# A change to a kernel

A Trainium2 kernel in raw Bass. Each change is traced through the code before it is run; then its result is given, and at the end why.

## The inputs

From the reference program:

~~~python
kernel_name = 'mk_gnn_ffn_d2_gnn_r32_1cc710'
~~~

The reference program's inputs, by name, type and shape:

~~~text
x: float32 [3125, 256]
src: int32 [50000]
dst: int32 [50000]
edge_weight: float32 [50000]
L0_gnn_weight: float32 [256, 256]
L0_gnn_bias: float32 [256]
L0_ffn_W_gat: float32 [256, 16]
L0_ffn_att_src: float32 [4, 4]
L0_ffn_att_dst: float32 [4, 4]
L0_ffn_b_gat: float32 [16]
L0_ffn_ln_gamma: float32 [16]
L0_ffn_ln_beta: float32 [16]
L0_ffn_W1: float32 [4, 256, 512]
L0_ffn_b1: float32 [4, 512]
L0_ffn_W2: float32 [4, 512, 256]
L0_ffn_b2: float32 [4, 256]
L0_ffn_edge_index: int32 [2, 32768]
L1_gnn_W1: float32 [256, 256]
L1_gnn_as1: float32 [4, 64]
L1_gnn_ad1: float32 [4, 64]
L1_gnn_b1: float32 [256]
L1_gnn_W2: float32 [256, 256]
L1_gnn_as2: float32 [4, 64]
L1_gnn_ad2: float32 [4, 64]
L1_gnn_b2: float32 [256]
L1_gnn_WN: float32 [256, 256]
L1_gnn_asN: float32 [4, 64]
L1_gnn_adN: float32 [4, 64]
L1_gnn_bN: float32 [256]
L1_ffn_Wr: float32 [256, 8]
L1_ffn_br: float32 [8]
L1_ffn_W1: float32 [8, 256, 512]
L1_ffn_b1: float32 [8, 512]
L1_ffn_W2: float32 [8, 512, 256]
L1_ffn_b2: float32 [8, 256]
L1_ffn_gamma: float32 [256]
L1_ffn_beta: float32 [256]
~~~

## The kernel

This version passes the check below. Parts that the changes do not touch are left out, as marked.

~~~python
from contextlib import ExitStack
import concourse.bass as bass
from concourse import mybir
P = 128
N = 3125
D = 256
E = 50000
EG = 32768
NT = (N + P - 1) // P
LAST = N - (NT - 1) * P
F = 512
WORK = 17476
# ... lines 13 to 15 left out
GN = 5
HEADS = 4
QD = 4
GROUP = 24
DB = 32
STEP = 2.0 ** 50
NS = 4 * NT
# ... lines 23 to 41 left out
        self.eng, self.sem, self.n, self.base, self.i, self.per = eng, sem, 0, 0, None, 0
# ... lines 43 to 47 left out
    def next(self, ins):
        ins.then_inc(self.sem, 1)
        self.n += 1
        at = self.base + self.n
        self.eng.wait_ge(self.sem, at if self.i is None else self.i * self.per + at)
def setup(nc, block, m, x_in):
    made, zeroed, iotas = m.sem("const_made"), m.sem("x_zeroed"), m.sem("iota_made")
    steps, prefixed = m.sem("setup_steps"), m.sem("setup_prefixed")
    @block.gpsimd
    def _(pool):
        nc.gpsimd.memset(m.ident[:, :], 0.0).then_inc(made, 1)
        nc.gpsimd.memset(m.before[:, :], 1.0).then_inc(made, 1)
        nc.gpsimd.iota(m.iota_i[:, :], pattern=[[1, P]], base=0, channel_multiplier=0).then_inc(iotas, 1)
        nc.gpsimd.iota(m.iota_w[:, :], pattern=[[1, NCF]], base=0, channel_multiplier=0).then_inc(iotas, 1)
        nc.gpsimd.iota(m.pid_i[:, :], pattern=[[1, 2]], base=0, channel_multiplier=1).then_inc(iotas, 1)
        pool.wait_ge(made, 2)
        nc.gpsimd.affine_select(out=m.ident[:, :], in_=m.ident[:, :], compare_op=ALU.not_equal, fill=1.0, base=0,
                                pattern=[[-1, P]], channel_multiplier=1).then_inc(made, 1)
        nc.gpsimd.affine_select(out=m.before[:, :], in_=m.before[:, :], compare_op=ALU.is_gt, fill=0.0, base=0,
                                pattern=[[1, P]], channel_multiplier=-1).then_inc(made, 1)
# ... lines 68 to 88 left out
    def _(sp):
        sp.dma_start(m.x[:, 0:NT - 1, :], x_in[0:(NT - 1) * P, :].rearrange("(t p) d -> p t d", p=P)).then_inc(m.x_loaded, 16)
        sp.wait_ge(zeroed, 1)
        sp.dma_start(m.x[0:LAST, NT - 1, :], x_in[(NT - 1) * P:N, :]).then_inc(m.x_loaded, 16)
# ... lines 93 to 101 left out
        ins = nc.tensor.transpose(m.psum[1][0:n, k * P:(k + 1) * P], hi[:, at:at + n], m.ident[:, :])
# ... lines 103 to 122 left out
def rank_on_vector(nc, dve, m, chain, fc, groups, keyed, turned, hot, owned, ends, sums, counted, taken, hi, own, nchunk, cend, small, slots):
    blocks = rank_blocks(fc)
    width = len(blocks) * P
    keys = m.rank_keys[:, 0:width]
    ps_before, ps_total, ps_own = m.psum[0][:, 0:NT], m.psum[0][:, 64:64 + NT], m.psum[0][:, 128:128 + NT]
    total, add, total_i = small
# ... lines 129 to 135 left out
        ins = nc.vector.tensor_copy(keys[0:n, k * P:(k + 1) * P], m.psum[1][0:n, k * P:(k + 1) * P])
    chain.next(ins)
    for slot in slots:
        ins = nc.vector.memset(slot, 0.0)
# ... lines 140 to 164 left out
def place_edges(nc, block, m, name, x_in, key_in, val_in, w_in, rec_dram, record, row, bucket):
# ... lines 166 to 172 left out
    steps, spans, spanned, passed, brought = (m.sem(f"{name}_{s}") for s in ("steps", "spans", "spanned", "passed", "brought"))
    keyed, turned, hot, owned, ends, sums, counted, taken = (
# ... lines 175 to 178 left out
    own, total, nchunk, cend, add = (small[:, k, 0:NT] for k in range(5))
# ... lines 180 to 184 left out
    def _(sp):
        sp.wait_ge(cleared, 1)
        sp.dma_start(key[0:pf, :], key_in[0:pf * fc].rearrange("(p f) -> p f", f=fc)).then_inc(loaded, 16)
        sp.dma_start(key[pf:pf + 1, 0:rest], key_in[pf * fc:edges].rearrange("(p f) -> p f", f=rest)).then_inc(loaded, 16)
        sp.wait_ge(cleared, 2)
        for to, part in ((val, val_in), (w, w_in)):
            sp.dma_start(to[0:pf, :], part[0:pf * fc].rearrange("(p f) -> p f", f=fc)).then_inc(brought, 16)
            sp.dma_start(to[pf:pf + 1, 0:rest], part[pf * fc:edges].rearrange("(p f) -> p f", f=rest)).then_inc(brought, 16)
        sp.wait_ge(cleared, 3)
        for k in range(COPIES):
            sp.dma_start(rec_dram[k][0:dummy, :].rearrange("(p c) k -> p (c k)", p=P), m.empty).then_inc(rec_filled, 16)
    @block.vector
    def _(dve):
        nc.vector.memset(key, NT * P).then_inc(cleared, 1)
        nc.vector.memset(val, 0)
        nc.vector.memset(w, 0.0).then_inc(cleared, 1)
        nc.vector.memset(m.empty, 0.0).then_inc(cleared, 1)
    setup(nc, block, m, x_in)
    @block.sync
    def _(sp):
        sp.wait_ge(rec_filled, 16 * COPIES)
    @block.tensor
    def _(pe):
        rank_on_tensor(nc, pe, m, fc, 1, keyed, turned, hot, owned, ends, sums, counted, taken, hi, own)
        pe.wait_ge(spans, 1)
        nc.tensor.transpose(ps_span, span[:, 0, :], m.ident[:, :]).then_inc(spanned, 1)
        pe.wait_ge(passed, 1)
        nc.tensor.matmul(ps_bucket, m.ones[0:NT, :], past, start=True, stop=True).then_inc(counted, 1)
    @block.vector
    def _(dve):
        chain = Chain(dve, steps)
# ... lines 216 to 237 left out
def place_fine(nc, block, m, name, key_in, val_in, nch, record, bucket, own_hot, starts, trip_count):
# ... lines 239 to 242 left out
    steps, spans, spanned, hots, summed = (m.sem(f"{name}_{s}") for s in ("steps", "spans", "spanned", "hots", "summed"))
    keyed, turned_in, hot, owned, ends, sums, counted, taken = (
# ... lines 245 to 250 left out
    total, add = (small[:, 3 + k, 0:NT] for k in range(2))
# ... lines 252 to 254 left out
    turned = m.fine_turned[0:NS, :]
# ... lines 256 to 258 left out
    def _(sp):
        sp.wait_ge(cleared, 1)
        for to, part in ((key, key_in), (val, val_in)):
            sp.dma_start(to[0:pf, :], part[0:pf * fc].rearrange("(p f) -> p f", f=fc)).then_inc(loaded, 16)
            if rest:
                sp.dma_start(to[pf:pf + 1, 0:rest], part[pf * fc:edges].rearrange("(p f) -> p f", f=rest)).then_inc(loaded, 16)
    @block.tensor
    def _(pe):
        rank_on_tensor(nc, pe, m, fc, 4, keyed, turned_in, hot, owned, ends, sums, counted, taken, hi, own)
        pe.wait_ge(spans, 1)
        nc.tensor.transpose(ps_span[:, 0, :], span[:, 0, :], m.ident[:, :])
        nc.tensor.transpose(ps_span[:, 1, :], span[:, 1, :], m.ident[:, :]).then_inc(spanned, 1)
        pe.wait_ge(hots, 1)
        nc.tensor.matmul(ps_bucket, m.pid_wide[0:NS, :], own_hot, start=True, stop=True)
        nc.tensor.matmul(ps_start, m.ones[0:NS, :], start_hot, start=True, stop=True).then_inc(summed, 1)
    @block.vector
    def _(dve):
        chain = Chain(dve, steps)
# ... lines 277 to 312 left out
        dve.wait_ge(summed, 1)
# ... lines 314 to 319 left out
def permute_edges(nc, block, m, name, edges, nch, record, lows, rows):
    fc, ncol = columns_for(edges), nch
    built, scaled, moved, steps = (m.sem(f"{name}_{s}") for s in ("built", "scaled", "moved", "steps"))
# ... lines 323 to 327 left out
    def _(dve):
        chain = Chain(dve, steps)
        for f in range(fc):
            s = f % PERM
            if f >= PERM:
                dve.wait_ge(moved, f - PERM + 1)
# ... lines 334 to 340 left out
        dve.wait_ge(moved, fc)
# ... lines 342 to 348 left out
    def _(act):
        for f in range(fc):
            if scaled_by_act(f):
                s = f % PERM
                act.wait_ge(built, f + 1)
                nc.scalar.activation(row_hot[s][:, 0, :], m.perm_raw[s], ACT.Copy, scale=high[:, f:f + 1])
                nc.scalar.activation(row_hot[s][:, 1, :], m.perm_raw[s], ACT.Copy, scale=low[:, f:f + 1]).then_inc(scaled, 1)
    @block.tensor
    def _(pe):
        for f in range(fc):
            s = f % PERM
            if scaled_by_act(f):
                pe.wait_ge(scaled, scaled_until(f))
            else:
                pe.wait_ge(built, f + 1)
            for k in range(2):
                ins = nc.tensor.matmul(ps[k], row_hot[s][:, k, :], col_hot[s], start=f == 0, stop=f == fc - 1)
            ins.then_inc(moved, 1)
# ... lines 367 to 370 left out
    def _(pool):
        for f in range(fc):
            s = f % COPIES
            if f >= COPIES:
                pool.wait_ge(sent[s], 16 * (f // COPIES))
            nc.gpsimd.indirect_dma_start(
                out=rec_dram[s], out_offset=bass.IndirectOffsetOnAxis(ap=row[:, f:f + 1], axis=0),
                in_=record[:, f, :], in_offset=None).then_inc(sent[s], 16)
        for s in range(COPIES):
            pool.wait_ge(sent[s], 16 * (fc // COPIES))
def merge_edges(nc, block, m, name, edges, rec_dram, rec, index, ranked):
    ncol = NCS
    steps, back = m.sem(f"{name}_steps"), m.sem(f"{name}_back")
    parts = m.work[:, 0:COPIES * 3 * ncol].rearrange("p (k c) -> p k c", k=COPIES)
    @block.sync
    def _(sp):
        sp.wait_ge(ranked, 1)
        for k in range(COPIES):
            sp.wait_ge(m.scatter_sent[k], 16 * (columns_for(edges) // COPIES))
            sp.dma_start(parts[:, k, :], rec_dram[k][0:P * ncol, :].rearrange("(p c) k -> p (c k)", p=P)).then_inc(back, 16)
    @block.vector
    def _(dve):
        chain = Chain(dve, steps)
        dve.wait_ge(back, 16 * COPIES)
        nc.vector.tensor_tensor(parts[:, 0, :], parts[:, 0, :], parts[:, 1, :], ALU.add)
        chain.next(nc.vector.tensor_tensor(parts[:, 2, :], parts[:, 2, :], parts[:, 3, :], ALU.add))
        chain.next(nc.vector.tensor_copy(m.small[:, 0:1], m.ones[:, 0:1]))
        chain.next(nc.vector.tensor_tensor(rec, parts[:, 0, :], parts[:, 2, :], ALU.add))
        low = rec.rearrange("p (c k) -> p c k", k=3)[:, :, 0]
        nc.vector.tensor_copy(index, rec.rearrange("p (c k) -> p c k", k=3)[:, :, 1])
        chain.next(nc.vector.tensor_scalar(low, low, -1.0, None, ALU.add))
class Norm:
    def __init__(self, m, name, src, dst):
        self.summed, self.squared, self.filled, self.steps, self.done = (
            m.sem(f"{name}_{s}") for s in ("summed", "squared", "filled", "steps", "done"))
        self.mean, self.var, self.std = (m.stats[:, k, 0:NT] for k in range(3))
        self.m, self.src, self.dst = m, src, dst
    def sums(self, nc, chain, g):
        at = slice(g * GN, (g + 1) * GN)
        chain.next(nc.vector.tensor_reduce(self.mean[:, at], self.src[:, at, :], AX.X, ALU.add))
        nc.vector.tensor_scalar(self.mean[:, at], self.mean[:, at], -1.0 / D, None, ALU.mult).then_inc(self.summed, 1)
    def squares(self, nc, act, g):
        at = slice(g * GN, (g + 1) * GN)
        act.wait_ge(self.summed, g + 1)
        for t in range(g * GN, (g + 1) * GN):
            ins = nc.scalar.activation(self.m.squares[:, t % GN, :], self.src[:, t, :], ACT.Square, bias=self.mean[:, t:t + 1],
                                       accum_out=self.var[:, t:t + 1])
        ins.then_inc(self.filled, 1)
        act.wait_ge(self.filled, g + 1)
        nc.scalar.activation(self.std[:, at], self.var[:, at], ACT.Sqrt, scale=1.0 / D, bias=self.m.eps[:, 0:1]).then_inc(self.squared, 1)
    def scale(self, nc, dve, chain, g):
        at = slice(g * GN, (g + 1) * GN)
        dve.wait_ge(self.squared, g + 1)
        chain.next(nc.vector.reciprocal(self.std[:, at], self.std[:, at]))
        for t in range(g * GN, (g + 1) * GN):
            ins = nc.vector.tensor_scalar(self.dst[:, t, :], self.src[:, t, :], self.mean[:, t:t + 1], self.std[:, t:t + 1], ALU.add, ALU.mult)
        ins.then_inc(self.done, 1)
def norm_rows(nc, block, m, norm, loaded=None):
    groups = NT // GN
    @block.vector
    def _(dve):
        chain = Chain(dve, norm.steps)
        if loaded is not None:
            dve.wait_ge(loaded, 32)
        for g in range(groups):
            norm.sums(nc, chain, g)
        dve.wait_ge(norm.summed, groups)
        for g in range(groups):
            norm.scale(nc, dve, chain, g)
        dve.wait_ge(norm.done, groups)
    @block.scalar
# ... lines 442 to 448 stand in the diff
    hw = HEADS * w1
    rw = hw + HEADS if att else width
    loaded, folded, turned, copied, made, taken, stored, atted, at_taken, steps = (
        m.sem(f"{name}_{s}") for s in ("loaded", "folded", "turned", "copied", "made", "taken", "stored", "atted", "attaken", "steps"))
# ... lines 453 to 458 stand in the diff
        return [(src[DB * j:DB * (j + 1), GN * g:GN * (g + 1), h * dh:(h + 1) * dh],
                 of_group[DB * h:DB * (h + 1), :, :].rearrange("p (t j) w -> p t j w", j=4)[:, :, j, 0:dh]) for h in range(HEADS) for j in range(4)]
    TB = 3
    ps_t = [m.psum[j][:, 0:2 * P].rearrange("p (k n) -> p k n", k=2) for j in range(TB)]
    n_w = width + 2 * HEADS if att else width
# ... lines 464 to 473 left out
    def _(sp):
        sp.dma_start(wt[:, :, 0:width], w_in.rearrange("(k p) n -> p k n", p=P)).then_inc(loaded, 16)
        if att:
            sp.dma_start(m.att[:, 0, 0:width], att_src.rearrange("h c -> (h c)").partition_broadcast(P)).then_inc(loaded, 16)
            sp.dma_start(m.att[:, 1, 0:width], att_dst.rearrange("h c -> (h c)").partition_broadcast(P)).then_inc(loaded, 16)
        if bias_in is not None:
            sp.dma_start(m.bias[:, :], bias_in.partition_broadcast(P)).then_inc(loaded, 16)
        for t in range(NT):
            sp.wait_ge(taken, t + 1)
            sp.dma_start(table[t * P:(t + 1) * P, 0:rw], rows[:, t, 0:rw]).then_inc(stored, 16)
        n_stored = NT
        if att:
            sp.wait_ge(at_taken, (NT + 3) // 4)
            sp.dma_start(at_dram[:, :], m.at_rows[0:2 * HEADS, :]).then_inc(stored, 16)
# ... lines 488 to 490 left out
    def _(act):
        def keep_ends(g):
            last = min(4 * g + 4, NT)
# ... lines 494 to 500 stand in the diff
            if prior == 1:
                nc.scalar.activation(turned_tile(t), ps_t[t % TB], ACT.Relu).then_inc(copied, 1)
            else:
                nc.scalar.copy(turned_tile(t), ps_t[t % TB]).then_inc(copied, 1)
# ... lines 505 to 510 left out
    def _(pe):
        def turn(t):
            if t >= TB:
                pe.wait_ge(copied, t - TB + 1)
            if after is not None:
                pe.wait_ge(after, t // GN + 1)
            for k in range(2):
                ins = nc.tensor.transpose(ps_t[t % TB][:, k, :], src[:, t, k * P:(k + 1) * P], m.ident[:, :])
            ins.then_inc(turned, 1)
        def turn_ends(t):
# ... lines 521 to 523 left out
            nc.tensor.transpose(ps_a[t // 4 % 2][:, t % 4 * P:(t % 4 + 1) * P], rows[:, t, rows_ends], m.ident[:, :]).then_inc(atted, 1)
# ... lines 525 to 530 left out
        for t in range(NT):
            if t + 2 < NT:
                turn(t + 2)
            pe.wait_ge(copied, t + 1)
# ... lines 535 to 545 left out
    if prior is not None:
        @block.gpsimd
        def _(pool):
            for g in range(NT // GN):
                pool.wait_ge(scaled, g + 1)
                for out, part in places(g)[:POOLED]:
                    ins = nc.gpsimd.tensor_copy(out, part)
                ins.then_inc(moved, 1)
    @block.vector
    def _(dve):
        chain = Chain(dve, steps)
        def settle(g):
            of, tiles = slice(4 * GN * g, 4 * GN * (g + 1)), slice(GN * g, GN * (g + 1))
# ... lines 559 to 561 left out
            nc.vector.tensor_tensor(sums[:, of, 0:dh], sums[:, of, 0:dh], den.unsqueeze(2).to_broadcast([P, 4 * GN, dh]), ALU.mult).then_inc(scaled, 1)
            dve.wait_ge(scaled, g + 1)
# ... lines 564 to 566 left out
            dve.wait_ge(moved, g + 1)
            if prior == 0:
                nc.vector.scalar_tensor_tensor(src[:, tiles, :], src[:, tiles, :], 0.0, m.xn[:, tiles, :], ALU.max, ALU.add).then_inc(after, 1)
            else:
                dve.sem_inc(after, 1)
        def fold():
            prod = m.prod[:, :, 0:width]
            dve.wait_ge(loaded, 48 if bias_in is None else 64)
# ... lines 575 to 578 left out
        def take(t):
            dve.wait_ge(made, t + 1)
            if not att:
                nc.vector.tensor_copy(rows[:, t, 0:width], ps_h[t % TB]).then_inc(taken, 1)
                return
            heads = rows[:, t, 0:hw].rearrange("p (h w) -> p h w", h=HEADS)
            made_h = ps_h[t % TB][:, 0:width].rearrange("p (h c) -> p h c", h=HEADS)
            if bias_in is None:
                nc.vector.tensor_copy(heads[:, :, 0:dh], made_h)
            else:
                nc.vector.tensor_tensor(heads[:, :, 0:dh], made_h, m.bias[:, :].rearrange("p (h c) -> p h c", h=HEADS), ALU.add)
            nc.vector.tensor_copy(rows[:, t, rows_ends], ps_h[t % TB][:, width:n_w]).then_inc(taken, 1)
        def ones_for(tiles):
            nc.vector.memset(rows[:, tiles, 0:hw].rearrange("p t (h w) -> p t h w", h=HEADS)[:, :, :, dh], 1.0)
        if prior is None:
# ... lines 594 to 600 stand in the diff
            fold()
            settle(1)
            for g in range(NT // GN):
                ones_for(slice(GN * g, GN * (g + 1)))
# ... lines 605 to 608 left out
def sum_edges(nc, block, m, name, table, rec, index, bucket, bias_in, edges, nch, record, lows, sources):
    hot, summed, taken, biased, built, scaled, moved, steps, loaded = (
        m.sem(f"{name}_{s}") for s in ("hot", "summed", "taken", "biased", "built", "scaled", "moved", "steps", "loaded"))
# ... lines 612 to 624 left out
    def _(sp):
        sp.dma_start(m.bias[:, :], bias_in.partition_broadcast(P)).then_inc(loaded, 16)
    @block.vector
    def _(dve):
        def mark(c):
            if c >= PS:
                dve.wait_ge(summed, c - PS + 1)
            nc.vector.tensor_scalar(f.hot[c % PS][:, :], m.iota[:, :], part[:, c, 0:1], part[:, c, 2:3], ALU.is_equal, ALU.mult).then_inc(hot, 1)
        def take(c, b):
            dve.wait_ge(summed, c + 1)
# ... lines 635 to 637 left out
        def build(g):
            s = g % PERM
            if g >= PERM:
                dve.wait_ge(moved, g - PERM + 1)
            nc.vector.tensor_scalar(col_hot[s], m.iota_wide[:, 0:nch], to_col[:, g:g + 1], None, ALU.is_equal)
            nc.vector.tensor_scalar(m.perm_raw[s], m.iota_wide[:, 0:P], to_row[:, g:g + 1], None, ALU.is_equal).then_inc(built, 1)
        def unpack():
            chain = Chain(dve, steps)
            dve.wait_ge(moved, fc)
# ... lines 647 to 655 left out
        nc.vector.tensor_tensor(m.x[:, :, :], m.x[:, :, :], m.bias[:, :].unsqueeze(1).to_broadcast([P, NT, D]), ALU.add).then_inc(biased, 1)
# ... lines 657 to 670 left out
    def _(pool):
        for c in range(NCS):
            if c >= RS:
                pool.wait_ge(summed, c - RS + 1)
            nc.gpsimd.indirect_dma_start(
                out=f.rows[c % RS][:, :], out_offset=None, in_=table,
                in_offset=bass.IndirectOffsetOnAxis(ap=index[:, c:c + 1], axis=0)).then_inc(landed[c % RS], 16)
    @block.scalar
    def _(act):
        for g in range(fc):
            s = g % PERM
            act.wait_ge(built, g + 1)
            nc.scalar.activation(row_hot[s][:, 0, :], m.perm_raw[s], ACT.Copy, scale=high[:, g:g + 1])
            nc.scalar.activation(row_hot[s][:, 1, :], m.perm_raw[s], ACT.Copy, scale=low[:, g:g + 1]).then_inc(scaled, 1)
    @block.tensor
    def _(pe):
        def move(g):
            pe.wait_ge(scaled, g + 1)
            for k in range(2):
                ins = nc.tensor.matmul(ps_moved[k], row_hot[g % PERM][:, k, :], col_hot[g % PERM], start=g == 0, stop=g == fc - 1)
            ins.then_inc(moved, 1)
        for c in range(NCS):
# ... lines 693 to 696 left out
            nc.tensor.matmul(ps[c % PS], f.hot[c % PS][:, :], f.rows[c % RS][:, :], start=True, stop=True).then_inc(summed, 1)
            for g in range(due(c - behind), due(c - behind + 1)):
                move(g)
def attend_edges(nc, block, m, name, width, table, at_dram, nch, lows, rows_in, bucket, own_hot, starts, trip_count):
    dh = width // HEADS
# ... lines 702 to 705 left out
    s_ = lambda n: m.sem(f"{name}_{n}")
    passed, staged, fenced, masked, turned, reduced, lifted, leaked, top, exped, shrunk, turned2, evacd, summed, taken, steps, acc_in, at_in, tabled, ready = (
# ... lines 708 to 725 left out
    def _(sp):
        sp.dma_start(f.at[0:NS, :, :], at_dram.rearrange("q (s d) -> s q d", d=DB)).then_inc(at_in, 16)
        for h in range(HEADS):
            sp.dma_start(acc[DB * h:DB * (h + 1), :, :], table[:, h * w1:(h + 1) * w1].rearrange("(s d) c -> d s c", d=DB)).then_inc(acc_in, 16)
        sp.wait_ge(acc_in, 16 * HEADS)
    @block.gpsimd
    def _(pool):
# ... lines 733 to 742 left out
        trips = pool.value_load(trip_count, min_val=least, max_val=most)
# ... lines 744 to 749 left out
    def _(dve):
# ... lines 751 to 775 left out
        def body(q, k, turn, last=None):
# ... lines 777 to 802 left out
            dve.wait_ge(steps, q * 3 + 3)
# ... lines 804 to 814 left out
        trips = dve.value_load(trip_count, min_val=least, max_val=most)
# ... lines 816 to 829 left out
    def _(act):
# ... lines 831 to 852 left out
        def back(q, s):
            act.wait_ge(turned2, q * QD + QD)
            if not isinstance(q, int) or q >= 2:
                act.wait_ge(summed, q + (-1))
# ... lines 857 to 870 left out
        trips = act.value_load(trip_count, min_val=least, max_val=most)
# ... lines 872 to 879 left out
    def _(pe):
        def turn(q, s):
# ... lines 882 to 886 left out
            ins.then_inc(turned, 1)
        def turn_back(q, s):
            if not isinstance(q, int) or q >= 2:
                pe.wait_ge(evacd, q + (-1))
            for t in range(QD):
                pe.wait_ge(exped, q * QD + t + 1)
                nc.tensor.transpose(ps_p[s % 2][:, t * P:(t + 1) * P], f.pt[s % 2][:, t, :], m.ident[:, :]).then_inc(turned2, 1)
        def add_rows(q, s):
# ... lines 895 to 901 left out
            ins.then_inc(summed, 1)
# ... lines 903 to 911 left out
        trips = pe.value_load(trip_count, min_val=least, max_val=most)
# ... lines 913 to 918 left out
        for k in range(U):
            body(trips * U + (U + k), k, last=k)
def attended(nc, m, chain, width):
    dh = width // HEADS
    acc = m.acc[:, :, :].rearrange("p t d -> p (t d)")[:, 0:NS * (dh + 1)].rearrange("p (s w) -> p s w", s=NS)
    den = m.den[:, :, :].rearrange("p t h -> p (t h)")
    chain.next(nc.vector.tensor_scalar(den, acc[:, :, dh], 1e-16, None, ALU.add))
    chain.next(nc.vector.reciprocal(den, den))
    chain.next(nc.vector.tensor_tensor(acc[:, :, 0:dh], acc[:, :, 0:dh], den.unsqueeze(2).to_broadcast([P, NS, dh]), ALU.mult))
    pairs = [(acc[DB * h:DB * (h + 1), :, :].rearrange("p (t j) w -> p t j w", j=4)[:, :, j, 0:dh], h, j) for h in range(HEADS) for j in range(4)]
# ... lines 929 to 963 stand in the diff
        def turned_out(g):
            for j in range(GN):
                t = g * GN + j
                act.wait_ge(turned, t + 1)
                nc.scalar.copy(m.xt[:, :, t * P:(t + 1) * P], ps_t[j]).then_inc(out, 1)
        copies(0)
        copies(1)
        for g in range(groups):
# ... lines 972 to 993 stand in the diff
        norm_chain = Chain(dve, norm.steps)
        def settle(g):
            of = slice(4 * GN * g, 4 * GN * (g + 1))
            den = m.den[:, :, :].rearrange("p t h -> p (t h)")[:, of]
            chain.next(nc.vector.tensor_scalar(den, sums[:, of, dh], 1e-16, None, ALU.add))
# ... lines 999 to 1016 stand in the diff
        for g in range(groups):
            if g + 1 < groups:
                settle(g + 1)
            join(g)
# ... lines 1021 to 1027 stand in the diff
    W = 16
    at = [11100]
    def take(*shape):
        n = 1
        for d in shape:
            n *= d
        v = m.work[:, at[0]:at[0] + n]
# ... lines 1035 to 1048 left out
    def _(sp):
        for k, a in enumerate((b_in, gamma_in, beta_in)):
            sp.dma_start(m.bias[:, k * W:(k + 1) * W], a.partition_broadcast(P)).then_inc(loaded, 16)
    @block.vector
    def _(dve):
        chain = Chain(dve, steps)
# ... lines 1055 to 1074 left out
        nc.vector.tensor_tensor(sc, sc, wide(top, NE), ALU.subtract).then_inc(to_exp, 1)
        chain.next(nc.vector.tensor_scalar(rank, rank, 2.0, None, ALU.is_lt))
        dve.wait_ge(exped, 1)
        chain.next(nc.vector.tensor_tensor(sc, sc, rank, ALU.mult))
# ... lines 1079 to 1090 stand in the diff
    chain.next(nc.vector.tensor_tensor(gt, at_j, at_i, ALU.is_gt))
    chain.next(nc.vector.tensor_tensor(eq, at_j, at_i, ALU.is_equal))
# ... lines 1093 to 1099 stand in the diff
    loaded, steps, logits_in, e1, e1d, e2, e2d, e3, e3d, index, wide_in = (
        m.sem(f"{name}_{s}") for s in ("loaded", "steps", "logits", "e1", "e1d", "e2", "e2d", "e3", "e3d", "index", "wide"))
    got, first = m.expert_got, m.expert_first
    work = m.work
    mu = work[:, 12256:12258]
    muw = work[:, 12300:12300 + 2 * P].rearrange("p (k n) -> p k n", k=2)
    wr = work[:, 12600:12600 + 2 * NE].rearrange("p (k e) -> p k e", k=2)
    br = work[:, 12620:12620 + NE]
    rw, ex, scl = work[:, 12640:12648], work[:, 12650:12658], work[:, 12660:12668]
# ... lines 1109 to 1118 left out
    def _(sp):
        sp.dma_start(wr, wr_in.rearrange("(k p) e -> p k e", p=P)).then_inc(loaded, 16)
        sp.dma_start(br, br_in.partition_broadcast(P)).then_inc(loaded, 16)
        sp.wait_ge(index, 1)
        for k in range(2):
            e = sp.value_load(chosen[0:1, k:k + 1], min_val=0, max_val=NE - 1)
            sp.dma_start(m.w1[k][:, :, :], w1_in[bass.ds(e, 1), :, :].rearrange("o (k p) f -> p (o k) f", p=P)).then_inc(first[k], 16)
            with nc.allow_non_contiguous_dma(reason="512 biases to the partitions of their features"):
# ... lines 1127 to 1143 stand in the diff
        chain.next(nc.vector.tensor_tensor(rw, ps_logit, br, ALU.add))
        for n, (ready, done) in enumerate(((e1, e1d), (e2, e2d))):
            chain.next(nc.vector.tensor_reduce(top, rw, AX.X, ALU.max))
            nc.vector.tensor_scalar(rw, rw, top, None, ALU.subtract).then_inc(ready, 1)
            dve.wait_ge(done, 1)
# ... lines 1149 to 1164 left out
        nc.vector.tensor_tensor(diff, val[:, 1:2], val[:, 0:1], ALU.subtract).then_inc(e3, 1)
        dve.wait_ge(e3d, 1)
        chain.next(nc.vector.tensor_scalar(tot, diff, 1.0, None, ALU.add))
        chain.next(nc.vector.reciprocal(tot, tot))
# ... lines 1169 to 1182 stand in the diff
    ps_h = [m.psum_all[:, 2 * b:2 * b + 2, 0:half] for b in range(2)]
    ps_y = [m.psum[4 + j % 4][:, 0:D] for j in range(GN)]
    trips = NT // GN
    assert trips % 2 == 1
    KF = F // P
    ht = [m.work[:, s * KF * GN * P:(s + 1) * KF * GN * P].rearrange("p (k n) -> p k n", k=KF) for s in range(2)]
    @block.sync
    def _(sp):
        if params is not None:
            w1_in, b1_in, w2_in, b2_in = params
            for e in range(ne):
# ... lines 1194 to 1196 left out
                sp.dma_start(m.w1[s][:, :, :], w1_in[e].rearrange("(k p) f -> p k f", p=P)).then_inc(loaded[s], 16)
                sp.dma_start(m.w2[s][:, :, :], w2_in[e].rearrange("(k p) d -> p k d", p=P)).then_inc(loaded[s], 16)
                with nc.allow_non_contiguous_dma(reason="512 biases to the partitions of their features"):
                    sp.dma_start(m.b1[s][:, :], b1_in[e].rearrange("(k p) -> p k", p=P)).then_inc(loaded[s], 16)
                sp.dma_start(m.b2[s][:, :], b2_in[e].partition_broadcast(P)).then_inc(loaded[s], 16)
    @block.tensor
    def _(pe):
        def hide(e, i):
            w1 = m.w1[e % 2]
            for f in range(KF):
                pe.wait_ge(gelud, i * KF + (e * trips * KF + f + 1))
# ... lines 1208 to 1212 left out
        def show(e, i, s):
            w2 = m.w2[e % 2]
            pe.wait_ge(gelud, i * KF + (e * trips * KF + KF + 2))
# ... lines 1216 to 1225 left out
        else:
            pe.wait_ge(turned, NT)
# ... lines 1228 to 1245 left out
    def _(act):
        def gelu(e, i, s):
            for f in range(KF):
                act.wait_ge(hidden, i * KF + (e * trips * KF + f + 1))
                act.wait_ge(made, i * GN + (e * NT + 1))
                nc.scalar.activation(ht[s][:, f, :].rearrange("p (a n) -> p a n", a=2), ps_h[f % 2], ACT.Gelu,
                                     bias=m.b1[e % 2][:, f:f + 1]).then_inc(gelud, 1)
        act.sem_inc(gelud, 2)
        for e in range(ne):
# ... lines 1255 to 1258 left out
            if norm is not None and e == ne - 1:
                for i in range(trips):
                    gelu(e, i, (e + i) % 2)
                    if i >= 2:
                        norm.squares(nc, act, i - 2)
# ... lines 1264 to 1269 stand in the diff
            gelu(e, trips - 1, e % 2)
    @block.vector
    def _(dve):
        def add(e, i):
            for j in range(GN):
                t = i * GN + j
                gate = m.gates[:, e, bass.ds(t, 1)]
# ... lines 1277 to 1306 left out
class Finish:
    def __init__(self, m, norm):
        self.loaded, self.based, self.scaled, self.made, self.stored = (m.sem(f"fin_{s}") for s in ("loaded", "based", "scaled", "made", "stored"))
        self.m, self.norm = m, norm
    def begin(self, nc, dve):
        m = self.m
        dve.wait_ge(self.loaded, 32)
        nc.vector.tensor_tensor(m.x[:, :, :], m.x[:, :, :], m.prod[:, 0, :].unsqueeze(1).to_broadcast([P, NT, D]), ALU.add).then_inc(self.based, 1)
        dve.wait_ge(self.based, 1)
    def group(self, nc, dve, g):
        m = self.m
        at = slice(g * GN, (g + 1) * GN)
        dve.wait_ge(self.norm.done, g + 1)
# ... lines 1320 to 1331 stand in the diff
                first, last = g * GN, min((g + 1) * GN, NT - 1)
                sp.dma_start(y_out[first * P:last * P, :].rearrange("(t p) d -> p t d", p=P), m.xn[:, first:last, :]).then_inc(self.stored, 16)
                n_stored += 16
            sp.dma_start(y_out[(NT - 1) * P:N, :], m.xn[0:LAST, NT - 1, :]).then_inc(self.stored, 16)
            sp.wait_ge(self.stored, n_stored + 16)
class Memory:
    turn = 0
    semaphores = None
def memory(nc, ctx):
    m = Memory()
    def sb(name, shape, dt=F32):
        return ctx.enter_context(nc.sbuf_tensor(name, shape, dt))
    m.dma_sem = lambda name: ctx.enter_context(nc.semaphore(name))
    m.x = sb("x", [P, NT, D])
    m.xn = sb("xn", [P, NT, D])
# ... lines 1347 to 1350 left out
    m.work = sb("work", [P, WORK])
# ... lines 1352 to 1383 left out
    m.squares = m.work[:, 9800:9800 + GN * D].rearrange("p (k d) -> p k d", k=GN)
# ... lines 1385 to 1390 left out
    m.trips = sb("trips", [P, 3], I32)
    m.ident, m.before, m.ones, m.iota = (sb(n, [P, P]) for n in ("ident", "before", "ones", "iota"))
    m.iota_i = m.work[:, 0:P].bitcast(I32)
    m.iota_w = m.work[:, 400:400 + NCF].bitcast(I32)
    m.pid_i = m.work[:, 300:302].bitcast(I32)
    m.iotac, m.pid, m.dummy, m.lower = sb("iotac", [P, NCF]), sb("pid", [P, 2]), sb("dummy_rows", [P, 2]), sb("lower", [P, 8, 8])
    m.stats = sb("stats", [P, 3, NT])
    m.eps = sb("eps", [P, 1])
    m.bias, m.prod, m.att = sb("bias", [P, D]), sb("prod", [P, 2, D]), sb("att", [P, 2, D])
# ... lines 1400 to 1406 stand in the diff
    at = [0]
    def view(*shape):
        n = 1
        for d in shape:
            n *= d
        v = m.work[:, at[0]:at[0] + n]
# ... lines 1413 to 1442 left out
    m.psum_all = ctx.enter_context(nc.psum_tensor("psum", [P, 8, 512], F32))
    m.psum = [m.psum_all[:, k, :] for k in range(8)]
    return m
SEMAPHORES = 52
class Stage:
    def __init__(self, nc, m):
        self.nc, self.m = nc, m
        if m.semaphores is None:
            m.semaphores = max(nc.free_semaphores) + 1 - 2 * SEMAPHORES
    def __enter__(self):
# ... lines 1453 to 1456 left out
        m.sem = lambda name: self.ctx.enter_context(nc.semaphore(name, num=next(numbers)))
        self.block = nc.Block()
        block = self.block.__enter__()
        @block.sync
        def _(sp):
            sp.sem_clear(range(other, other + SEMAPHORES))
# ... lines 1463 to 1467 left out
def program(nc, a, y_out):
    with ExitStack() as ctx:
# ... lines 1470 to 1474 left out
        ends_att = nc.dram_tensor("ends_att", [2 * HEADS, NT * P], F32).ap()
        sorted_dram = [nc.dram_tensor(f"sorted{c}", [P * NCS + P, 3], F32).ap() for c in range(COPIES)]
        xn, hidden = m.xn[:, :, :], m.hidden
# ... lines 1478 to 1488 left out
        with Stage(nc, m) as block:
            scatter_edges(nc, block, m, "scatter", E, sorted_dram, m.record, m.row)
            norm = Norm(m, "norm0", m.x[:, :, :], xn)
# ... lines 1492 to 1495 left out
            ranked = m.sem("ranked")
            @block.vector
            def _(dve):
                dve.sem_inc(ranked, 1)
            permute_edges(nc, block, m, "permute2", E, NCF, m.fine_record[1], m.lows[1][:, :], m.sources[1][:, :])
            merge_edges(nc, block, m, "merge", E, sorted_dram, m.rec[:, :], m.index[:, :], ranked)
        with Stage(nc, m) as block:
            sum_edges(nc, block, m, "sum", table_sum, m.rec[:, :], m.index, m.bucket[0], a["L0_gnn_bias"],
# ... lines 1504 to 1537 stand in the diff
        "L1_gnn_b2", "L1_gnn_WN", "L1_gnn_asN", "L1_gnn_adN", "L1_gnn_bN", "L1_ffn_Wr", "L1_ffn_br", "L1_ffn_W1", "L1_ffn_b1",
        "L1_ffn_W2", "L1_ffn_b2", "L1_ffn_gamma", "L1_ffn_beta"]
def kernel(**inputs):
    import numpy as _np
# ... lines 1542 to 1554 left out
~~~

## The check

Each version is built for the chip and then run in the instruction-level simulator with its race detector on. The run must end, and the outputs must be finite and agree with the reference within bounds. A version can fail by a data race, a semaphore race, a deadlock, NaN or inf, wrong values, a read of memory that it has not written, or a refusal by the build. The simulator fills memory that was never written with NaN and refuses most reads of bytes that still belong to an earlier tile.

## Change 1, to the kernel above

~~~diff
--- before.py
+++ after.py
@@ -442,7 +442,7 @@
     def _(act):
         for g in range(groups):
             norm.squares(nc, act, g)
-def project(nc, block, m, name, w_in, width, src, table, att_src=None, att_dst=None, at_dram=None, keep_t=None, after=None, bias_in=None, prior=None):
+def project(nc, block, m, name, w_in, width, src, table, att_src=None, att_dst=None, at_dram=None, keep_t=None, after=None, bias_in=None, prior=None, norm=None):
     att = att_src is not None
     dh = width // HEADS
     w1 = dh + 1 if att else dh
@@ -453,6 +453,8 @@
     POOLED = 6
     if prior is not None:
         scaled, moved, after = (m.sem(f"{name}_{s}") for s in ("scaled", "moved", "settled"))
+    if norm is not None:
+        after = norm.done
     sums = m.acc[:, :, :].rearrange("p t d -> p (t d)")[:, 0:NS * (dh + 1)].rearrange("p (s w) -> p s w", s=NS)
     def places(g):
         of_group = sums[:, 4 * GN * g:4 * GN * (g + 1), :]
@@ -494,7 +496,12 @@
             act.wait_ge(atted, last)
             n = (last - 4 * g) * P
             nc.scalar.copy(m.at_rows[0:2 * HEADS, g * 4 * P:g * 4 * P + n], ps_a[g % 2][:, 0:n]).then_inc(at_taken, 1)
+        if norm is not None:
+            norm.squares(nc, act, 0)
+            norm.squares(nc, act, 1)
         for t in range(NT):
+            if norm is not None and t % GN == 0 and 0 < t // GN < NT // GN - 1:
+                norm.squares(nc, act, t // GN + 1)
             act.wait_ge(turned, t + 1)
             if t >= XS and keep_t is None:
                 act.wait_ge(made, t - XS + 1)
@@ -594,7 +601,14 @@
             if att:
                 ones_for(slice(0, NT))
                 fold()
+            if norm is not None:
+                norm_chain = Chain(dve, norm.steps)
+                for g in range(NT // GN):
+                    norm.sums(nc, norm_chain, g)
+                norm.scale(nc, dve, norm_chain, 0)
             for t in range(NT):
+                if norm is not None and t % GN == 0 and t // GN + 1 < NT // GN:
+                    norm.scale(nc, dve, norm_chain, t // GN + 1)
                 take(t)
         else:
             settle(0)
@@ -929,35 +943,43 @@
     return pairs
 def at_node(out, h, j, dh):
     return out[DB * j:DB * (j + 1), :, h * dh:(h + 1) * dh]
-def finish_layer(nc, block, m, name, norm):
-    steps, scaled, moved, copied, joined, based, turned, out, summed = (
-        m.sem(f"{name}_{s}") for s in ("steps", "scaled", "moved", "copied", "joined", "based", "turned", "out", "summed"))
+def finish_layer(nc, block, m, name, norm, routing):
+    steps, scaled, moved, copied, placed, joined, based, turned, out, summed = (
+        m.sem(f"{name}_{s}") for s in ("steps", "scaled", "moved", "copied", "placed", "joined", "based", "turned", "out", "summed"))
+    HELD = len(m.finish_rows)
     dh = D // HEADS
     groups = NT // GN
-    POOLED, COPIED = 6, 5
+    POOLED, COPIED = 6, 6
+    routing.needs(out, summed)
     sums = m.acc[:, :, :].rearrange("p t d -> p (t d)")[:, 0:NS * (dh + 1)].rearrange("p (s w) -> p s w", s=NS)
     held = m.finish_rows
     ps_t = [m.psum[j][:, 0:2 * P].rearrange("p (k n) -> p k n", k=2) for j in range(GN)]
-    ps_mean = m.psum_all[:, 6:8, 0]
+    ps_mean = routing.ps_mean
     def places(g):
         of_group = sums[:, 4 * GN * g:4 * GN * (g + 1), :]
-        return [(held[g % 2][DB * j:DB * (j + 1), :, h * dh:(h + 1) * dh],
+        return [(held[g % HELD][DB * j:DB * (j + 1), :, h * dh:(h + 1) * dh],
                  of_group[DB * h:DB * (h + 1), :, :].rearrange("p (t j) w -> p t j w", j=4)[:, :, j, 0:dh]) for h in range(HEADS) for j in range(4)]
     @block.gpsimd
     def _(pool):
         for g in range(groups):
             pool.wait_ge(scaled, g + 1)
-            if g >= 2:
-                pool.wait_ge(based, g - 1)
+            if g:
+                pool.wait_ge(joined, g)
+            if g >= HELD:
+                pool.wait_ge(based, g - HELD + 1)
             for to, part in places(g)[:POOLED]:
                 ins = nc.gpsimd.tensor_copy(to, part)
             ins.then_inc(moved, 1)
+            pool.wait_ge(moved, g + 1)
+            pool.wait_ge(copied, g + 1)
+            pool.wait_ge(placed, g + 1)
+            nc.gpsimd.tensor_tensor(held[g % HELD], held[g % HELD], m.xn[:, GN * g:GN * (g + 1), :], ALU.add).then_inc(joined, 1)
     @block.scalar
     def _(act):
         def copies(g):
             act.wait_ge(scaled, g + 1)
-            if g >= 2:
-                act.wait_ge(based, g - 1)
+            if g >= HELD:
+                act.wait_ge(based, g - HELD + 1)
             for to, part in places(g)[POOLED:POOLED + COPIED]:
                 ins = nc.scalar.copy(to, part)
             ins.then_inc(copied, 1)
@@ -972,22 +994,36 @@
             norm.squares(nc, act, g)
             if g + 2 < groups:
                 copies(g + 2)
-            if g:
+            if 0 < g < groups - 1:
                 turned_out(g - 1)
+        turned_out(groups - 3)
+        routing.on_scalar(act)
+        turned_out(groups - 2)
         turned_out(groups - 1)
     @block.tensor
     def _(pe):
-        for t in range(NT):
-            n = P if t < NT - 1 else LAST
-            pe.wait_ge(norm.done, t // GN + 1)
-            if t >= GN:
-                pe.wait_ge(out, t - GN + 1)
-            for k in range(2):
-                ins = nc.tensor.transpose(ps_t[t % GN][:, k, :], m.xn[:, t, k * P:(k + 1) * P], m.ident[:, :])
-            ins.then_inc(turned, 1)
-            for k in range(2):
-                ins = nc.tensor.matmul(ps_mean[:, k:k + 1], m.xn[0:n, t, k * P:(k + 1) * P], m.ones[0:n, 0:1], start=t == 0, stop=t == NT - 1)
-        ins.then_inc(summed, 1)
+        def column_sums(g):
+            pe.wait_ge(norm.done, g + 1)
+            for t in range(g * GN, (g + 1) * GN):
+                n = P if t < NT - 1 else LAST
+                for k in range(2):
+                    ins = nc.tensor.matmul(ps_mean[:, k:k + 1], m.xn[0:n, t, k * P:(k + 1) * P], m.ones[0:n, 0:1], start=t == 0, stop=t == NT - 1)
+            return ins
+        def transposes(g):
+            for t in range(g * GN, (g + 1) * GN):
+                if t >= GN:
+                    pe.wait_ge(out, t - GN + 1)
+                for k in range(2):
+                    ins = nc.tensor.transpose(ps_t[t % GN][:, k, :], m.xn[:, t, k * P:(k + 1) * P], m.ident[:, :])
+                ins.then_inc(turned, 1)
+        for g in range(groups - 2):
+            column_sums(g)
+            transposes(g)
+        column_sums(groups - 2)
+        column_sums(groups - 1).then_inc(summed, 1)
+        routing.on_tensor(pe)
+        transposes(groups - 2)
+        transposes(groups - 1)
     @block.vector
     def _(dve):
         chain = Chain(dve, steps)
@@ -999,18 +1035,15 @@
             chain.next(nc.vector.reciprocal(den, den))
             nc.vector.tensor_tensor(sums[:, of, 0:dh], sums[:, of, 0:dh], den.unsqueeze(2).to_broadcast([P, 4 * GN, dh]), ALU.mult).then_inc(scaled, 1)
             dve.wait_ge(scaled, g + 1)
-            if g >= 2:
-                dve.wait_ge(based, g - 1)
+            if g >= HELD:
+                dve.wait_ge(based, g - HELD + 1)
             for to, part in places(g)[POOLED + COPIED:]:
                 ins = nc.vector.tensor_copy(to, part)
-            chain.next(ins)
+            ins.then_inc(placed, 1)
         def join(g):
             tiles = slice(GN * g, GN * (g + 1))
-            dve.wait_ge(moved, g + 1)
-            dve.wait_ge(copied, g + 1)
-            nc.vector.tensor_tensor(held[g % 2], held[g % 2], m.xn[:, tiles, :], ALU.add).then_inc(joined, 1)
             dve.wait_ge(joined, g + 1)
-            nc.vector.scalar_tensor_tensor(m.x[:, tiles, :], held[g % 2], 0.0, m.x[:, tiles, :], ALU.max, ALU.add).then_inc(based, 1)
+            nc.vector.scalar_tensor_tensor(m.x[:, tiles, :], held[g % HELD], 0.0, m.x[:, tiles, :], ALU.max, ALU.add).then_inc(based, 1)
             dve.wait_ge(based, g + 1)
             norm.sums(nc, norm_chain, g)
         settle(0)
@@ -1021,7 +1054,8 @@
             if g:
                 norm.scale(nc, dve, norm_chain, g - 1)
         norm.scale(nc, dve, norm_chain, groups - 1)
-    return out, summed, ps_mean
+        routing.on_vector(dve)
+    return out
 def gate_nodes(nc, block, m, name, b_in, gamma_in, beta_in):
     NE = 4
     loaded, steps, var_ready, std_ready, to_exp, exped = (m.sem(f"{name}_{s}") for s in ("loaded", "steps", "var", "std", "toexp", "exped"))
@@ -1079,12 +1113,12 @@
         chain.next(nc.vector.tensor_reduce(tot, sc, AX.X, ALU.add))
         chain.next(nc.vector.reciprocal(tot, tot))
         chain.next(nc.vector.tensor_tensor(m.gates[:, :, :].rearrange("p e t -> p t e"), sc, wide(tot, NE), ALU.mult))
-    @block.scalar
-    def _(act):
+    def on_scalar(act):
         act.wait_ge(var_ready, 1)
         nc.scalar.activation(std, var, ACT.Sqrt).then_inc(std_ready, 1)
         act.wait_ge(to_exp, 1)
         nc.scalar.activation(sc, sc, ACT.Exp).then_inc(exped, 1)
+    return on_scalar
 def rank_of(nc, m, chain, sc, gt, eq, rank, ne, nt):
     at_j = sc.unsqueeze(2).to_broadcast([P, nt, ne, ne])
     at_i = sc.unsqueeze(3).to_broadcast([P, nt, ne, ne])
@@ -1093,7 +1127,10 @@
     chain.next(nc.vector.tensor_tensor(eq, eq, m.lower[:, 0:ne, 0:ne].unsqueeze(1).to_broadcast([P, nt, ne, ne]), ALU.mult))
     chain.next(nc.vector.tensor_tensor(gt, gt, eq, ALU.add))
     chain.next(nc.vector.tensor_reduce(rank, gt, AX.X, ALU.add))
-def route(nc, block, m, name, wr_in, br_in, w1_in, b1_in, w2_in, b2_in, column_sums, ps_mean):
+class Route:
+    def needs(self, turned, column_sums):
+        self.turned, self.column_sums = turned, column_sums
+def route(nc, block, m, name, wr_in, br_in, w1_in, b1_in, w2_in, b2_in):
     NE = 8
     capacity = float(-(-int(N * 1.25) // NE))
     assert capacity == 489.0
@@ -1127,17 +1164,17 @@
                 sp.dma_start(m.b1[k][:, :], b1_in[bass.ds(e, 1), :].rearrange("o (k p) -> p (o k)", p=P)).then_inc(first[k], 16)
             sp.dma_start(m.w2[k][:, :, :], w2_in[bass.ds(e, 1), :, :].rearrange("o (k p) d -> p (o k) d", p=P)).then_inc(got[k], 16)
             sp.dma_start(m.b2[k][:, :], b2_in[bass.ds(e, 1), :].rearrange("o d -> (o d)").partition_broadcast(P)).then_inc(got[k], 16)
-    @block.tensor
-    def _(pe):
+    routing = Route()
+    routing.ps_mean = ps_mean = m.psum_all[:, 6:8, 0]
+    def on_tensor(pe):
         pe.wait_ge(wide_in, 1)
         pe.wait_ge(loaded, 32)
         for k in range(2):
             ins = nc.tensor.matmul(ps_logit, muw[:, k, :], wr[:, k, :], start=k == 0, stop=k == 1)
         ins.then_inc(logits_in, 1)
-    @block.vector
-    def _(dve):
+    def on_vector(dve):
         chain = Chain(dve, steps)
-        dve.wait_ge(column_sums, 1)
+        dve.wait_ge(routing.column_sums, 1)
         chain.next(nc.vector.tensor_scalar(mu, ps_mean, 1.0 / N, None, ALU.mult))
         nc.vector.tensor_copy(muw, mu.unsqueeze(2).to_broadcast([P, 2, P])).then_inc(wide_in, 1)
         dve.wait_ge(logits_in, 1)
@@ -1169,14 +1206,16 @@
         chain.next(nc.vector.tensor_copy(m.gates[:, 0, :], tot.to_broadcast([P, NT])))
         chain.next(nc.vector.tensor_tensor(tot, tot, diff, ALU.mult))
         chain.next(nc.vector.tensor_copy(m.gates[:, 1, :], tot.to_broadcast([P, NT])))
-    @block.scalar
-    def _(act):
+    def on_scalar(act):
         for ready, done in ((e1, e1d), (e2, e2d)):
             act.wait_ge(ready, 1)
             nc.scalar.activation(ex, rw, ACT.Exp).then_inc(done, 1)
         act.wait_ge(e3, 1)
         nc.scalar.activation(diff, diff, ACT.Exp).then_inc(e3d, 1)
-def experts(nc, block, m, name, ne, out, params=None, turned=None, norm=None, end=None):
+        nc.scalar.activation(m.idle[:, 0:1], m.ones[:, 0:1], ACT.Gelu)
+    routing.on_tensor, routing.on_vector, routing.on_scalar = on_tensor, on_vector, on_scalar
+    return routing
+def experts(nc, block, m, name, ne, out, params=None, turned=None, norm=None, end=None, gates=None):
     loaded = [m.sem(f"{name}_loaded{s}") for s in range(2)]
     hidden, gelud, made, added, biased = (m.sem(f"{name}_{s}") for s in ("hidden", "gelud", "made", "added", "biased"))
     half = GN * P // 2
@@ -1264,6 +1303,12 @@
                 for g in range(trips - 2, trips):
                     norm.squares(nc, act, g)
                 continue
+            if gates is not None and e == 0:
+                for i in range(trips):
+                    gelu(e, i, (e + i) % 2)
+                    if i == 0:
+                        gates(act)
+                continue
             with act.Fori(0, trips // 2) as i:
                 for u in range(2):
                     gelu(e, i * 2 + u, (e + u) % 2)
@@ -1320,12 +1365,16 @@
         nc.vector.tensor_tensor(m.xn[:, at, :], m.xn[:, at, :], m.bias[:, :].unsqueeze(1).to_broadcast([P, GN, D]), ALU.mult).then_inc(self.scaled, 1)
         dve.wait_ge(self.scaled, g + 1)
         nc.vector.tensor_tensor(m.xn[:, at, :], m.xn[:, at, :], m.x[:, at, :], ALU.add).then_inc(self.made, 1)
-    def store(self, block, gamma_in, beta_in, y_out):
+    def load(self, block, gamma_in, beta_in):
         m = self.m
         @block.sync
         def _(sp):
             sp.dma_start(m.bias[:, :], gamma_in.partition_broadcast(P)).then_inc(self.loaded, 16)
             sp.dma_start(m.prod[:, 0, :], beta_in.partition_broadcast(P)).then_inc(self.loaded, 16)
+    def store(self, block, y_out):
+        m = self.m
+        @block.sync
+        def _(sp):
             n_stored = 0
             for g in range(NT // GN):
                 sp.wait_ge(self.made, g + 1)
@@ -1400,7 +1449,7 @@
     m.small, m.idle = sb("small", [P, 16]), sb("idle", [P, 1])
     m.gates = sb("gates", [P, 4, NT])
     m.expert_rows = sb("expert_rows", [P, 14], I32)
-    m.finish_rows = [m.work[:, b:b + GN * D].rearrange("p (t d) -> p t d", t=GN) for b in (12900, 12900 + GN * D)]
+    m.finish_rows = [m.work[:, b:b + GN * D].rearrange("p (t d) -> p t d", t=GN) for b in (0, GN * D, 2 * GN * D)]
     m.slot_xt = [m.work[:, 256 * j:256 * (j + 1)].rearrange("p (k n) -> p k n", k=2) for j in range(4)]
     m.w_mat = m.work[:, 1100:1100 + 2 * (D + 2 * HEADS)].rearrange("p (k n) -> p k n", k=2)
     m.at_rows = m.work[:, 2000:2000 + NT * P]
@@ -1504,34 +1553,31 @@
                       EG, NCFG, m.fine_record[0], m.lows[0][:, :], m.sources[0][:, :])
         with Stage(nc, m) as block:
             norm = Norm(m, "norm1", m.x[:, :, :], xn)
-            norm_rows(nc, block, m, norm)
             project(nc, block, m, "gate", a["L0_ffn_W_gat"], 16, m.xn, table_gate, a["L0_ffn_att_src"], a["L0_ffn_att_dst"], ends_gate, keep_t=m.xt,
-                    after=norm.done)
+                    norm=norm)
         with Stage(nc, m) as block:
             attend_edges(nc, block, m, "gatt", 16, table_gate, ends_gate, NCFG, m.lows[0], m.sources[0], m.bucket[1], m.own_hot[0][0:NS, :],
                          m.starts[0][:, :], m.trips[0:1, 1:2])
         with Stage(nc, m) as block:
-            gate_nodes(nc, block, m, "gates", a["L0_ffn_b_gat"], a["L0_ffn_ln_gamma"], a["L0_ffn_ln_beta"])
-            experts(nc, block, m, "ffn0", 4, m.x, (a["L0_ffn_W1"], a["L0_ffn_b1"], a["L0_ffn_W2"], a["L0_ffn_b2"]))
+            gates = gate_nodes(nc, block, m, "gates", a["L0_ffn_b_gat"], a["L0_ffn_ln_gamma"], a["L0_ffn_ln_beta"])
+            experts(nc, block, m, "ffn0", 4, m.x, (a["L0_ffn_W1"], a["L0_ffn_b1"], a["L0_ffn_W2"], a["L0_ffn_b2"]), gates=gates,
+                    norm=Norm(m, "norm2", m.x[:, :, :], xn))
         layers = (("W1", "as1", "ad1", "b1"), ("W2", "as2", "ad2", "b2"), ("WN", "asN", "adN", "bN"))
         for k, (w, att_src, att_dst, b) in enumerate(layers):
             with Stage(nc, m) as block:
-                if k == 0:
-                    norm = Norm(m, "norm2", m.x[:, :, :], xn)
-                    norm_rows(nc, block, m, norm)
                 project(nc, block, m, f"l{k}p", a["L1_gnn_" + w], D, m.xn if k == 0 else hidden, table_att,
-                        a["L1_gnn_" + att_src], a["L1_gnn_" + att_dst], ends_att, after=None if k else norm.done, bias_in=a["L1_gnn_" + b], prior=k - 1 if k else None)
+                        a["L1_gnn_" + att_src], a["L1_gnn_" + att_dst], ends_att, bias_in=a["L1_gnn_" + b], prior=k - 1 if k else None)
             with Stage(nc, m) as block:
                 attend_edges(nc, block, m, f"l{k}e", D, table_att, ends_att, NCF, m.lows[1], m.sources[1], m.bucket[2], m.own_hot[1][0:NS, :],
                              m.starts[1][:, :], m.trips[0:1, 2:3])
         with Stage(nc, m) as block:
-            turned, column_sums, ps_mean = finish_layer(nc, block, m, "finish", Norm(m, "norm3", m.x[:, :, :], xn))
-            route(nc, block, m, "route", a["L1_ffn_Wr"], a["L1_ffn_br"], a["L1_ffn_W1"], a["L1_ffn_b1"], a["L1_ffn_W2"], a["L1_ffn_b2"],
-                  column_sums, ps_mean)
             norm = Norm(m, "norm4", xn, xn)
             end = Finish(m, norm)
+            end.load(block, a["L1_ffn_gamma"], a["L1_ffn_beta"])
+            routing = route(nc, block, m, "route", a["L1_ffn_Wr"], a["L1_ffn_br"], a["L1_ffn_W1"], a["L1_ffn_b1"], a["L1_ffn_W2"], a["L1_ffn_b2"])
+            turned = finish_layer(nc, block, m, "finish", Norm(m, "norm3", m.x[:, :, :], xn), routing)
             experts(nc, block, m, "ffn1", 2, m.xn, turned=turned, norm=norm, end=end)
-            end.store(block, a["L1_ffn_gamma"], a["L1_ffn_beta"], y_out)
+            end.store(block, y_out)
 _INS = ["x", "src", "dst", "edge_weight", "L0_gnn_weight", "L0_gnn_bias", "L0_ffn_W_gat", "L0_ffn_att_src", "L0_ffn_att_dst",
         "L0_ffn_b_gat", "L0_ffn_ln_gamma", "L0_ffn_ln_beta", "L0_ffn_W1", "L0_ffn_b1", "L0_ffn_W2", "L0_ffn_b2",
         "L0_ffn_edge_index", "L1_gnn_W1", "L1_gnn_as1", "L1_gnn_ad1", "L1_gnn_b1", "L1_gnn_W2", "L1_gnn_as2", "L1_gnn_ad2",
~~~

### Trace

1. The hunks, in order.
 - `project` gains `norm`. It sets `after = norm.done`, puts `norm.squares` on Act before and between the copies, and puts `norm.sums` on DVE before the takes and `norm.scale` before and between them.
 - `finish_layer` takes `routing`, gains a `placed` semaphore, uses HELD = 3 and COPIED = 6, and moves the xn add to Pool. On Act `turned_out` is reordered around the route; on PE column sums come before the last transposes.
 - `gate_nodes` returns its scalar part; `route` becomes closures plus a warming Gelu into `m.idle`.
 - `experts` takes `gates`.
 - `Finish` is split into `load` and `store`.
 - `finish_rows` moves from words 12900.. to 0..3839 of `m.work`.
 - `program` drops `norm_rows` twice and makes norm2 part of `ffn0`.

2. Gate projection, deadlock? NT = (3125+127)//128 = 25, so there are 5 groups. Act does squares 0 and 1, then squares 2, 3, 4 at t = 5, 10, 15. DVE does scale 0, then scale 1, 2, 3, 4 at t = 0, 5, 10, 15. PE turns two tiles ahead: at t = 3, `turn(5)` needs done 2, which scale(1) gave at DVE t = 0. At t = 8, `turn(10)` needs done 3, from scale(2) at DVE t = 5. That needs takes 0..4 (made 5, PE t = 4) and squares(2), which Act issues after copy 4. At t = 13, done 4 follows in the same way. No cycle appears in the printed lines.

3. The removed `dve.wait_ge(norm.summed, groups)`: does scale(g) read an unfinished `mean`? `scale` waits `squared >= g+1`, and Act reached that only after `act.wait_ge(self.summed, g + 1)`. The mean is ordered through Act.

4. Does `m.squares` (words 9800..11079) meet the projection's `rows`? Takes now run beside squares, where formerly they followed the norm. The definition of `rows` is left out, so this stays undecided.

5. `ffn0` with `gates`. Act does gelu(0,0), then the gate's Sqrt and Exp, then gelu(0,1..4). Slots are (0+i)%2, and the last is slot 0, as with `gelu(e, trips - 1, e % 2)` for e = 0. gelu(0,0) writes work 0..2559, while the gate's scratch starts at 11100. The gate's DVE chain waits on Act after gelu(0,0), which needs only PE, SP's loads and the initial increments; `made`'s initial value is left out. The DVE side of `norm` without `end` is left out too.

6. Finish, held rows. Three slots at 0, 1280 and 2560 end at 3840. Group 3 reuses slot 0: Pool, Act and DVE each wait `based >= 1`, which join(0) raises after reading it. DVE reaches settle(3) at g = 2, after join(0). Pool's add waits `moved`, `copied` and `placed` for its group, so all 16 pieces are present. POOLED + COPIED = 12 leaves 4 for DVE, so `ins` is bound. Both operands are in SBUF, which Pool may read. xn group g is overwritten by scale(g) only after join(g) waited on `joined`. These close.

7. Finish, Act's loop by hand with groups = 5. The loop is `for g in range(groups)`: squares(g), copies(g+2), and `if 0 < g < groups - 1: turned_out(g - 1)`.
 - g = 0: none.
 - g = 1: turned_out(0), `out` = 5.
 - g = 2: turned_out(1), `out` = 10.
 - g = 3: turned_out(2), `out` = 15.
 - g = 4: squares(4) only.

 After the loop comes `turned_out(groups - 3)`, which is turned_out(2) again. Its waits `turned >= 11..15` are already met, so it copies banks 0..4 a second time and brings `out` to 20. Then come route, turned_out(3) and turned_out(4). In total there are 30 increments for 25 tiles. The old loop did groups 0..3 inside and group 4 after, each once.

8. What do the five extra increments release? PE runs transposes(0..2) with their column sums, then column_sums(3), column_sums(4), `routing.on_tensor`, transposes(3), transposes(4). In `transposes`, tile t waits `out >= t - GN + 1`.
 - t = 15..19 wait 11..15. The first turned_out(2) meets these, so nothing makes PE wait for the second turned_out(2), whose reads of banks 0..4 happen on Act after squares(4). PE's path there goes through summed, `wide_in` and the logits, on DVE and PE. It includes squares(4) through norm.done, but not the second copies. Transposes(3) into `ps_t[0..4]` are therefore unordered with those reads.
 - t = 20..24 wait 16..20. They should mean that turned_out(3) has emptied the banks, yet the repeated turned_out(2) already gives 16..20.

9. Does another line hold transposes(4) back until turned_out(3)? Act sits in `routing.on_scalar`, waiting e1, e2 and e3. DVE raises those only after `logits_in`, which PE increments just before transposes(3). PE then issues transposes(3) and transposes(4) with every wait met or soon met. turned_out(3) waits only `turned >= 16..20`, which PE's own transposes raise. No line orders its reads of banks 0..4 before PE writes tiles 20..24 there. The Trainium skill's PSUM page says a TensorE write and a ScalarE read in one bank and quadrant at the same time are a collision that the hardware does not arbitrate. Tiles 15..19 of `m.xt` would also probably receive tiles 20..24.

10. A further effect: `experts` waits `pe.wait_ge(turned, NT)` with `turned` = `out`. `out` reaches 25 after turned_out(3), so hide may read `m.xt` columns of tiles 20..24 while turned_out(4) writes them. That is a second unordered pair.

11. Remaining places. `Finish.load` writes `m.bias` and `m.prod`, which the printed finish lines do not read earlier in the stage. Column sums have one start at t = 0 and one stop at t = 24, in banks 6 and 7, apart from transposes in 0..4. The warming Gelu reads `m.ones` and writes `m.idle`. The l0p stage drops `after`; the order rests on the stage boundary, whose lines are left out.

12. Weighing: the repeated turned_out(2) is present on every schedule and removes the ordering between Act's bank reads and PE's transposes. No deadlock follows, since extra increments only release waits early. Wrong values would come with it, but the unordered PSUM accesses are met first. The forecast is a data race in the finish stage.

Verdict before the run: it fails with a data race (chance of passing: 4 in 100).

### Result

The version failed with a data race.

~~~text
PsumBankConflict: PSUM bank conflict (core 0): PE WRITE(psum) and the earlier Activation READ(psum) both use PSUM bank 0, partitions 0-31, and nothing orders them: the earlier instruction is Activation instruction #7751 and engine PE is only synchronized with Activation instructions through #7750.
Prior Instruction I-41134 : ACT TensorCopy wait:S[finish_turned]>=11 out=[dt.float32@xt_set+1280:[[6400, 128], [3200, 2], [1, 128]]] in=[dt.float32@psum_set:[[4096, 128], [1, 256]]]  update:S[finish_out]++1
Current Instruction I-41272 :  PE Matmult wait:S[finish_out]>=11 out=[dt.float32@psum_set:[[4096, 128], [1, 128]]] in=[dt.float32@ident_set:[[128, 128], [1, 128]], dt.float32@xn_set+3840:[[6400, 128], [1, 128]]] start_tensor_calc=True stop_tensor_calc=True is_transpose=True tile_size=(128, 128) tile_position=(0, 0) 
~~~

## Trying a fix

Steps 7 and 8 found this. Activation #7751 is the repeated tile 10 copy (`xt_set+1280`, `finish_turned` at 11); PE's transpose reads tile 15 (`xn_set+3840`) and waits only `finish_out` at 11. The repair must leave one `turned_out(2)`; the loop's copy at g = 3 suffices.

~~~diff
--- before.py
+++ after.py
@@ -997,5 +997,4 @@
             if 0 < g < groups - 1:
                 turned_out(g - 1)
-        turned_out(groups - 3)
         routing.on_scalar(act)
         turned_out(groups - 2)
~~~

Act then copies each group once: `out` is 15 before the route, 20 after `turned_out(3)` and 25 after `turned_out(4)`. Transposes of tiles 20..24 wait for 16..20, and `experts` waits for all 25. The loop's `turned_out(2)` needs only scale(2), which does not need squares(4), so no cycle appears. Left-out lines of the experts and bank uses after the route could still hide a second fault; that risk looks small. Chance of passing: 89 in 100.

The patched version passed the check.

The run confirms that one copy per group leaves no race, deadlock or wrong value in the simulator; the patched version was not run on a chip. The patch cures the fault and adds no wait. It gives up only the repeated `turned_out(2)`. Ending the loop's condition at `groups - 2` and keeping the tail call would also copy each group once, with group 2 after squares(4); no run tested that.

## Why change 1 failed

The rule comes from the code: `transposes` reuses a bank by counting Act's copies, `pe.wait_ge(out, t - GN + 1)`, so each tile must raise `out` once. Before the change the loop's `if g:` ran groups 0 to 3 and the line after it group 4, which kept that count.

The order is missing on a chip too, where the two accesses could meet in the collision that step 9 takes from the PSUM page; the failing version was not run on one.

The trace in hindsight. Steps 7 and 8 decided it: group 2 copied twice, 30 increments for 25 tiles, and tiles 15..19 released by 11..15.

Step 10 is likely false in "a second unordered pair": it passes over `pe.wait_ge(gelud, i * KF + (e * trips * KF + f + 1))`. For i = 4, e = 0, f = 0 that is 17; the initial 2 leave 15 Gelus, all issued on Act after turned_out(4). Which `m.xt` columns hide reads is left out.

Step 9's pair, transposes(4) against turned_out(3), is real by the code but not the one reported; the patched version has neither it nor the early 25. Steps 4, 5 and 11 named left-out lines; the passing run removes those doubts for the simulator only.

To carry over. When a change moves calls out of a loop into an unrolled tail, list the groups that the loop condition still covers and total the increments: a group done twice gives the producer credit for buffers nobody has emptied.
